# A change to a kernel

A Trainium2 kernel in raw Bass. Each change is traced through the code before it is run; then its result is given, and at the end why.

## The inputs

The reference program's inputs, by name, type and shape:

~~~text
x: float32 [4, 512, 256]
ctx_1024: float32 [4, 512, 256]
g_xattn: float32 [1]
g_ffn: float32 [1]
L0_ffn_gate_w: float32 [16, 256]
L0_ffn_up_w: float32 [16, 1024, 256]
L0_ffn_up_b: float32 [16, 1024]
L0_ffn_gw: float32 [16, 1024, 256]
L0_ffn_gb: float32 [16, 1024]
L0_ffn_down_w: float32 [16, 256, 1024]
L0_ffn_down_b: float32 [16, 256]
L0_ffn_sh_gate_w: float32 [512, 256]
L0_ffn_sh_up_w: float32 [512, 256]
L0_ffn_sh_down_w: float32 [256, 512]
~~~

## The kernel

This version passes the check below. Parts that the changes do not touch are left out, as marked.

~~~python
import concourse.bass as bass
from concourse import mybir
from contextlib import ExitStack
# ... lines 4 to 9 stand in the diff
B, S, D = 4, 512, 256
ST = S // P
NT = B * ST
KC = D // P
NK = 32
W = S // NK
CELL = W + 1
# ... lines 17 to 25 stand in the diff
E_, CAP, F = 16, 256, 1024
FT = F // P
SH = 512
SF = SH // P
NTOK = B * S
HROW = D + E_
SEG = 8
SEGT = NTOK // SEG
def prepare_distances(nc, h):
    ctx = ExitStack()
    with ctx:
        sb = lambda name, shape, dt=F32: ctx.enter_context(nc.sbuf_tensor(name, shape, dt))
        sem = lambda name: ctx.enter_context(nc.semaphore(name))
        X = h["X"]
        C = h["C"]
        ident = h["ident"]
        XN = sb("XN", [P, NT, D])
        CT = sb("CT", [P, KC, B, S])
        XT = sb("XT", [P, KC, B, S])
        XSQ = sb("XSQ", [P, KC, B, S])
        junk = sb("junkA", [P, D])
# ... lines 47 to 50 left out
        bbrow = sb("bbrow", [1, B, S])
        ones = sb("onesA", [P, P])
        d2 = sb("d2", [P, B, S])
# ... lines 54 to 57 left out
        pidx = sb("pidx", [P, 2], I32)
# ... lines 59 to 71 left out
        block = ctx.enter_context(nc.Block())
        dd = h["dd"]
        @block.sync
        def _(sp):
            sp.dma_start(C[:, :, :], h["ctx"].rearrange("b (t p) d -> p (b t) d", p=P)).then_inc(c_in, 16)
            sp.wait_ge(zero_ready, 1)
            sp.dma_start(dd[:, 0:PAD, :], zpad[:, :].rearrange("p (r c) -> p r c", c=CELL)).then_inc(pad_out, 16)
            sp.dma_start(dd[:, PAD + S:DROWS, :], zpad[:, :].rearrange("p (r c) -> p r c", c=CELL)).then_inc(pad_out, 16)
            for it in range(ST):
                sp.wait_ge(w_evA, 2 * (it + 1))
                sp.wait_ge(w_evD, 2 * (it + 1))
                sp.dma_start(dd[:, PAD + it * P:PAD + (it + 1) * P, :], dt_[it % 2][:, :, :]).then_inc(d_out[it % 2], 16)
            sp.wait_ge(d_out0, 32)
            sp.wait_ge(d_out1, 32)
            sp.wait_ge(pad_out, 32)
        @block.gpsimd
        def _(pool):
            nc.gpsimd.memset(ident[:, :], 0.0).then_inc(pch, 1)
            pool.wait_ge(pch, 1)
            nc.gpsimd.affine_select(out=ident[:, :], in_=ident[:, :], compare_op=ALU.not_equal, fill=1.0, base=0,
                                    pattern=[[-1, P]], channel_multiplier=1).then_inc(ident_ready, 1)
            nc.gpsimd.memset(ones[:, :], 1.0).then_inc(ones_ready, 1)
            nc.gpsimd.memset(zpad[:, :], 0.0).then_inc(zero_ready, 1)
            nc.gpsimd.iota(pidx[:, 0:1], pattern=[[0, 1]], base=0, channel_multiplier=1).then_inc(pidx_ready, 1)
        @block.scalar
        def _(act):
            act.dma_start(X[:, :, :], h["x"].rearrange("b (t p) d -> p (b t) d", p=P)).then_inc(x_in, 16)
            act.wait_ge(c_in, 16)
            for i in range(NT):
                nc.scalar.activation(junk[:, :], C[:, i, :], ACT.Square, accum_out=aa[:, i:i + 1]).then_inc(ach, 1)
# ... lines 102 to 104 left out
            for g in range(KC * B):
                act.wait_ge(c_T, g + 1)
                nc.scalar.activation(CT[:, g % KC, g // KC, :], bank[g % 4][:, :], ACT.Copy, scale=-2.0).then_inc(c_Te, 1)
# ... lines 108 to 110 left out
            for it in range(ST):
# ... lines 112 to 116 left out
                for g in (0, 2):
# ... lines 118 to 120 left out
                    nc.scalar.activation(dt_[it % 2][:, :, 1 + 4 * g:5 + 4 * g].rearrange("p i w -> p w i"),
                                         bank[g][:, :].rearrange("p (w i) -> p w i", w=4), ACT.Copy).then_inc(w_evA, 1)
        @block.vector
        def _(dve):
            n = [0]
            def link(ins):
                n[0] += 1
                ins.then_inc(vch, 1)
                dve.wait_ge(vch, n[0])
            nc.vector.memset(lnhalf[:, :], -0.6931471805599453)
            dve.wait_ge(pidx_ready, 1)
# ... lines 132 to 137 stand in the diff
                last = nc.vector.bn_stats(bnst[:, i, :], X[:, i, :])
            link(last)
            for i in range(NT):
                last = nc.vector.bn_aggr(mv[:, i, :], bnst[:, i, :])
            link(last)
            nc.vector.tensor_scalar(out=sd[:, 0, :], in0=mv[:, :, 1], scalar1=EPS, scalar2=None, op0=ALU.add).then_inc(var_ready, 1)
            dve.wait_ge(root_ready, 1)
            dve.wait_ge(var_ready, 1)
            link(nc.vector.reciprocal(sd[:, 2, :], sd[:, 1, :]))
            link(nc.vector.tensor_tensor(out=sd[:, 3, :], in0=sd[:, 0, :], in1=sd[:, 2, :], op=ALU.mult))
            link(nc.vector.tensor_tensor(out=sd[:, 2, :], in0=sd[:, 3, :], in1=sd[:, 1, :], op=ALU.add))
            link(nc.vector.tensor_scalar(out=sd[:, 3, :], in0=sd[:, 2, :], scalar1=0.5, scalar2=None, op0=ALU.mult))
            link(nc.vector.reciprocal(sd[:, 2, :], sd[:, 3, :]))
            for i in range(NT):
                nc.vector.tensor_scalar(out=XN[:, i, :], in0=X[:, i, :], scalar1=mv[:, i, 0:1], scalar2=sd[:, 2, i:i + 1],
                                        op0=ALU.subtract, op1=ALU.mult).then_inc(xn_ready, 1)
# ... lines 154 to 159 left out
            for it in range(ST):
                if it:
                    dve.wait_ge(w_T, 4 * it)
                for b in range(B):
                    dve.wait_ge(d_done, 4 * it + b + 1)
                    nc.vector.tensor_scalar(out=d2[:, b, :], in0=bank[4 + b][:, :], scalar1=aa[:, b * ST + it:b * ST + it + 1],
                                            scalar2=TINY, op0=ALU.add, op1=ALU.max).then_inc(d_evac, 1)
# ... lines 167 to 171 left out
                nc.vector.tensor_tensor(out=root[:, :, :], in0=root[:, :, :], in1=XSQ[:, 0, :, :], op=ALU.add).then_inc(newton, 1)
# ... lines 173 to 181 left out
        def _(pe):
# ... lines 183 to 191 left out
            for g in range(KC * B):
                pe.wait_ge(xn_ready, (g // KC + 1) * ST)
# ... lines 194 to 208 left out
            for it in range(ST):
# ... lines 210 to 220 left out
                rv = root[:, :, :].rearrange("p b (k w) -> p (b k) w", w=W)
                for w in range(W):
                    last = nc.tensor.transpose(bank[w // 4][:, (w % 4) * P:(w % 4 + 1) * P], rv[:, :, w], ident[:, :])
                    if w % 4 == 3:
                        last.then_inc(w_T, 1)
def accumulate_costs(nc, h):
    ctx = ExitStack()
# ... lines 228 to 493 stand in the diff
        sb = lambda name, shape, dt=F32: ctx.enter_context(nc.sbuf_tensor(name, shape, dt))
        sem = lambda name: ctx.enter_context(nc.semaphore(name))
        X, ident, ids = h["X"], h["ident"], h["ids"]
        H = sb("H", [P, NT, D])
        HT = sb("HT", [P, KC, NTOK])
        bnst = sb("bnstR", [P, NT, 6])
        mv = sb("mvR", [P, NT, 2])
        sd = sb("sdR", [P, 4, NT])
        gw = sb("gwR", [E_, D])
        gz = sb("gz", [P, KC, SEG, P])
        swn = sb("swn", [P, 2, SF, D])
        sdn = sb("sdn", [P, KC, SH])
        swT = sb("swT", [P, 2, KC, SH])
        sdT = sb("sdT", [P, SF, D])
        sil = sb("sil", [P, 2, 512])
        hid = sb("hid", [P, 2, SF, 512])
        sout = sb("sout", [P, 2, 2 * D])
        score = sb("score", [P, SEGT])
        scT = sb("scT", [P, 2, P])
        junk = sb("junkR", [P, SEGT])
        T = sb("T", [P, 8])
        bit = sb("bit", [P, 1], I32)
# ... lines 516 to 537 left out
        s_done, s_ready, c_ready, t_done = sem("s_doneR"), sem("s_readyR"), sem("c_readyR"), sem("t_doneR")
# ... lines 539 to 547 left out
        block = ctx.enter_context(nc.Block())
        @block.sync
        def _(sp):
            sp.dma_start(gw[:, :], h["gate_w"]).then_inc(gw_in, 16)
            sp.dma_start(swn[:, 0, :, :], h["sh_gate_w"].rearrange("(t p) d -> p t d", p=P)).then_inc(w_in, 16)
            sp.dma_start(swn[:, 1, :, :], h["sh_up_w"].rearrange("(t p) d -> p t d", p=P)).then_inc(w_in, 16)
            sp.dma_start(sdn[:, :, :], h["sh_down_w"].rearrange("(t p) f -> p t f", p=P)).then_inc(w_in, 16)
            sp.wait_ge(h_ready, NT)
            sp.dma_start(hx[:, 0:D].rearrange("(t p) d -> p t d", p=P), H[:, :, :]).then_inc(hx_out, 16)
            sp.wait_ge(scT_ready, 1)
            hv = hx[:, D:HROW].rearrange("(s f p) e -> p f s e", f=2, p=P)
            for f in range(2):
                sp.dma_start(hv[:, f, :, :], scT[:, f, :].rearrange("p (s e) -> p s e", e=E_)).then_inc(hx_out, 16)
            av = accum.rearrange("(t p) d -> p t d", p=P)
            for n in range(2 * B):
                sp.wait_ge(so_ready, n + 1)
                sp.dma_start(av[:, 2 * n:2 * n + 2, :], sout[:, n % 2, :].rearrange("p (t d) -> p t d", t=2)).then_inc(so_out[n % 2], 16)
            sp.wait_ge(hx_out, 48)
            for i in range(2):
                sp.wait_ge(so_out[i], 16 * B)
        @block.gpsimd
        def _(pool):
            nc.gpsimd.iota(iot[:, :], pattern=[[1, P]], base=0, channel_multiplier=0).then_inc(pch, 1)
            nc.gpsimd.iota(posi[:, 2, 0:1], pattern=[[0, 1]], base=0, channel_multiplier=1).then_inc(pch, 1)
            nc.gpsimd.memset(gz[:, :, :, :], 0.0).then_inc(pch, 1)
            nc.gpsimd.memset(zero[:, :], 0.0).then_inc(pch, 1)
            nc.gpsimd.iota(bit[:, :], pattern=[[0, 1]], base=1 << ROUNDS, channel_multiplier=0).then_inc(pch, 1)
            nc.gpsimd.memset(T[:, :], 0.0).then_inc(pch, 1)
        @block.scalar
        def _(act):
# ... lines 578 to 592 left out
            for g in range(6):
                act.wait_ge(sw_T, g + 1)
                dst = swT[:, g // 2, g % 2, :] if g < 4 else sdT[:, 2 * (g - 4):2 * (g - 4) + 2, :].rearrange("p f d -> p (f d)")
# ... lines 596 to 610 left out
        def _(dve):
            n = [0]
            def link(ins):
                n[0] += 1
                ins.then_inc(vch, 1)
                dve.wait_ge(vch, n[0])
# ... lines 617 to 652 left out
            with dve.Fori(0, ROUNDS) as r:
# ... lines 654 to 658 left out
                nc.vector.tensor_scalar(out=junk[:, :], in0=score[:, :], scalar1=T[:, 1:2], scalar2=0.0, op0=ALU.is_ge, op1=ALU.add,
                                        accum_out=cnt[:, 0:1]).then_inc(t_done, 1)
# ... lines 661 to 666 left out
            nc.vector.tensor_scalar(out=gt[:, :], in0=score[:, :], scalar1=T[:, 0:1], scalar2=0.0, op0=ALU.is_gt, op1=ALU.add,
                                    accum_out=cnt[:, 0:1])
            nc.vector.tensor_scalar(out=eq[:, :], in0=score[:, :], scalar1=T[:, 0:1], scalar2=0.0, op0=ALU.is_equal, op1=ALU.add,
                                    accum_out=cnt[:, 1:2]).then_inc(t_done, 1)
# ... lines 671 to 722 left out
        def _(pe):
# ... lines 724 to 773 left out
            for g in range(6):
                if g >= 2:
                    pe.wait_ge(sw_Te, g - 1)
                for t in range(4):
                    if g < 4:
                        src = swn[:, g // 2, t, (g % 2) * P:(g % 2 + 1) * P]
                    else:
                        src = sdn[:, t % 2, (2 * (g - 4) + t // 2) * P:(2 * (g - 4) + t // 2 + 1) * P]
# ... lines 782 to 806 left out
def run_experts(nc, h):
    ctx = ExitStack()
    with ctx:
        sb = lambda name, shape, dt=F32: ctx.enter_context(nc.sbuf_tensor(name, shape, dt))
        sem = lambda name: ctx.enter_context(nc.semaphore(name))
        two = lambda name: [sem(f"{name}{i}") for i in range(2)]
        ident, ids = h["ident"], h["ids"]
# ... lines 814 to 824 left out
        tr = [ctx.enter_context(nc.psum_tensor(f"tr{i}", [P, 512], F32)) for i in range(3)]
# ... lines 826 to 833 left out
        block = ctx.enter_context(nc.Block())
        NG = 13
        uses = [5, 4, 4]
        WU, WG, WD = 0, FT * D, 2 * FT * D
# ... lines 838 to 846 left out
        def _(sp):
            sp.dma_start(bn[:, 0, :], h["up_b"].rearrange("e (t p) -> (e t) p", p=P)).then_inc(bn_in, 16)
            sp.dma_start(bn[:, 1, :], h["gb"].rearrange("e (t p) -> (e t) p", p=P)).then_inc(bn_in, 16)
            def load(n, k):
                    e = n * 2 + k
                    sp.dma_start(wn[k][:, WU:WG].rearrange("p (o t d) -> p o t d", o=1, t=FT), up_w[:, one(e), :, :]).then_inc(w_in[k], 16)
                    sp.dma_start(wn[k][:, WG:WD].rearrange("p (o t d) -> p o t d", o=1, t=FT), gw[:, one(e), :, :]).then_inc(w_in[k], 16)
                    sp.dma_start(wn[k][:, WD:].rearrange("p (o t f) -> p o t f", o=1, t=KC), dw[:, one(e), :, :]).then_inc(w_in[k], 16)
                    sp.dma_start(db[k][:, :].rearrange("p (o d) -> p o d", o=1), dbv[:, one(e), :]).then_inc(w_in[k], 16)
            for k in range(2):
                load(0, k)
            with sp.Fori(1, PAIRS) as n:
                for k in range(2):
                    sp.wait_ge(tr_done[2], n * 8 + (4 * k - 4))
                    sp.wait_ge(ou[k], n)
                    load(n, k)
        @block.gpsimd
        def _(pool):
# ... lines 865 to 890 left out
        def sources(q, k):
            if q < 8:
                m, kc, hf = q // 4, (q % 4) // 2, q % 2
                base = (WU, WG)[m]
# ... lines 895 to 906 left out
        def _(pe):
# ... lines 908 to 955 left out
        def _(act):
            def take(n, k):
                for q in range(0, NG, 3):
                    act.wait_ge(tr_done[0], n * 10 + (k * 5 + q // 3 + 1))
                    ins = nc.scalar.activation(target(q, k), tr[0][:, :], ACT.Copy)
# ... lines 961 to 983 left out
        def _(dve):
# ... lines 985 to 989 left out
            def hidden(n, k, e):
                for ft in range(FT):
                    dve.wait_ge(s_rdy, n * (2 * FT) + (k * FT + ft + 1))
                    dve.wait_ge(u_done, n * (2 * FT) + (k * FT + ft + 1))
                    col = bass.ds(e * FT + ft, 1) if not isinstance(e, int) else slice(e * FT + ft, e * FT + ft + 1)
                    nc.vector.scalar_tensor_tensor(out=hid[:, ft, :], in0=ups[ft % 2][:, :], scalar=bT[:, 0, col], in1=sil[:, ft % 2, :],
                                                   op0=ALU.add, op1=ALU.mult).then_inc(h_rdy, 1)
            def output(n, k, e):
                dve.wait_ge(o_done, n * 2 + (k + 1))
                dve.wait_ge(so_free[k], n + 1)
                for f in range(2):
                    nc.vector.tensor_tensor(out=tmp[:, f, :], in0=ops[:, f, :], in1=db[k][:, :], op=ALU.add).then_inc(t_rdy, 1)
                dve.wait_ge(t_rdy, n * 4 + (2 * k + 2))
                for f in range(2):
                    col = bass.ds(e + D, 1) if not isinstance(e, int) else slice(e + D, e + D + 1)
# ... lines 1005 to 1022 left out
def finish(nc, h):
    ctx = ExitStack()
    with ctx:
        sem = lambda name: ctx.enter_context(nc.semaphore(name))
        X, tg = h["X"], h["tg"]
        acc = ctx.enter_context(nc.sbuf_tensor("accF", [P, NT, D], F32))
        acc_in = [sem(f"acc_inF{b}") for b in range(B)]
        sums, stored = sem("sumsF"), sem("storedF")
        block = ctx.enter_context(nc.Block())
        av = h["accum"].rearrange("(t p) d -> p t d", p=P)
        ov = h["out"].rearrange("b (t p) d -> p (b t) d", p=P)
        @block.sync
        def _(sp):
            for b in range(B):
                sp.dma_start(acc[:, b * ST:(b + 1) * ST, :], av[:, b * ST:(b + 1) * ST, :]).then_inc(acc_in[b], 16)
            for b in range(B):
                sp.wait_ge(sums, b + 1)
                sp.dma_start(ov[:, b * ST:(b + 1) * ST, :], X[:, b * ST:(b + 1) * ST, :]).then_inc(stored, 16)
            sp.wait_ge(stored, 16 * B)
        @block.vector
        def _(dve):
            for b in range(B):
                dve.wait_ge(acc_in[b], 16)
                r = slice(b * ST, (b + 1) * ST)
                nc.vector.scalar_tensor_tensor(out=X[:, r, :], in0=acc[:, r, :], scalar=tg[:, 1:2], in1=X[:, r, :],
                                               op0=ALU.mult, op1=ALU.add).then_inc(sums, 1)
def build(nc, x, ctx_rows, g_xattn, g_ffn, gate_w, up_w, up_b, gw, gb, down_w, down_b, sh_gate_w, sh_up_w, sh_down_w, out):
    dram = lambda name, shape, dt=F32: nc.dram_tensor(name, shape, dt, kind="Internal").ap()
# ... lines 1051 to 1057 stand in the diff
    with ctx:
# ... lines 1059 to 1065 stand in the diff
        h["ids"] = sb("ids", [P, 2 * E_], I32)
        with ExitStack() as attend:
# ... lines 1068 to 1074 stand in the diff
        route(nc, h)
        run_experts(nc, h)
        finish(nc, h)
_INS = ['x', 'ctx_1024', 'g_xattn', 'g_ffn', 'L0_ffn_gate_w', 'L0_ffn_up_w', 'L0_ffn_up_b', 'L0_ffn_gw', 'L0_ffn_gb',
        'L0_ffn_down_w', 'L0_ffn_down_b', 'L0_ffn_sh_gate_w', 'L0_ffn_sh_up_w', 'L0_ffn_sh_down_w']
_OUT = (B, S, D)
def kernel(**inputs):
    import numpy as np
# ... lines 1083 to 1094 left out
~~~

## The check

Each version is built for the chip and then run in the instruction-level simulator with its race detector on. The run must end, and the outputs must be finite and agree with the reference within bounds. A version can fail by a data race, a semaphore race, a deadlock, NaN or inf, wrong values, a read of memory that it has not written, or a refusal by the build. The simulator fills memory that was never written with NaN and refuses most reads of bytes that still belong to an earlier tile.

## Change 1, to the kernel above

~~~diff
--- before.py
+++ after.py
@@ -4,6 +4,7 @@
 F32 = mybir.dt.float32
 BF16 = mybir.dt.bfloat16
 I32 = mybir.dt.int32
+F16 = mybir.dt.float16
 ALU = mybir.AluOpType
 ACT = mybir.ActivationFunctionType
 P = 128
@@ -17,9 +18,9 @@
 PAD = 32
 STEPS = S + NK
 HALF = 16
-LOOPS = STEPS // (2 * HALF)
+RING = 2 * HALF
+CHUNKS = STEPS // RING
 DROWS = PAD + S + NK
-MROW = 2 * W + 4
 BIG = 1e30
 EPS = 1e-5
 TINY = 1e-18
@@ -132,6 +133,8 @@
             link(nc.vector.tensor_scalar(out=pidx[:, 1:2], in0=pidx[:, 0:1], scalar1=NK - 1, scalar2=None, op0=ALU.bitwise_and))
             link(nc.vector.tensor_scalar(out=bcol[:, 0:1], in0=pidx[:, 1:2], scalar1=0.0, scalar2=BIG, op0=ALU.is_equal, op1=ALU.mult))
             link(nc.vector.tensor_scalar(out=h["first_block"][:, :], in0=pidx[:, 1:2], scalar1=0.0, scalar2=None, op0=ALU.is_equal))
+            link(nc.vector.tensor_scalar(out=h["not_first"][:, :], in0=pidx[:, 1:2], scalar1=0.0, scalar2=None, op0=ALU.not_equal))
+            link(nc.vector.tensor_copy(h["block_id"][:, :], pidx[:, 1:2]))
             link(nc.vector.tensor_scalar(out=h["last_block"][:, :], in0=pidx[:, 1:2], scalar1=float(NK - 1), scalar2=None, op0=ALU.is_equal))
             dve.wait_ge(x_in, 16)
             for i in range(NT):
@@ -228,266 +231,308 @@
     with ctx:
         sb = lambda name, shape, dt=F32: ctx.enter_context(nc.sbuf_tensor(name, shape, dt))
         sem = lambda name: ctx.enter_context(nc.semaphore(name))
-        RING = 2 * HALF
         GR = 4
         dist = [sb(f"dist{i}", [P, HALF * CELL]) for i in range(2)]
         rows = sb("rowsB", [P, RING + 1, CELL])
         upper = sb("upper", [P, RING, CELL])
         left0 = sb("left0", [P, 1])
         isup = sb("isup", [P, GR, W])
-        mring = sb("mring", [P, RING, 3, W], BF16)
-        marks = h["marks"]
-        tch, last_kept = sem("tchB"), sem("last_kept")
+        points = [sb(f"points{i}", [P, W, 2, RING]) for i in range(2)]
+        column = [sb(f"column{i}", [P, W, 2, RING]) for i in range(2)]
+        leave = [sb(f"leave{i}", [P, W, RING]) for i in range(2)]
+        exit_ = sb("exit", [P, W, RING + 1])
+        passed = sb("passed", [P, 2, RING])
+        dexit_ring = [sb(f"dexit_ring{i}", [P, RING]) for i in range(2)]
+        when = sb("when", [P, 2, STEPS])
+        when0 = sb("when0", [P, 2, STEPS])
+        tch, set_up = sem("tchB"), sem("set_upB")
         dist_in = [sem(f"dist_in{i}") for i in range(2)]
         rows_ready = [sem(f"rows_ready{i}") for i in range(2)]
-        marks_ready = [sem(f"marks_ready{i}") for i in range(2)]
-        marks_kept = [sem(f"marks_kept{i}") for i in range(2)]
+        points_ready, first_ready, column_ready = sem("points_ready"), sem("first_ready"), sem("column_ready")
+        leave_ready, leave_kept, exit_ready, exit_kept = sem("leave_ready"), sem("leave_kept"), sem("exit_ready"), sem("exit_kept")
+        dleave, dexit, steps = h["dleave"], h["dexit"], h["steps"]
         dd = h["dd"]
         skew = bass.AP(dd.tensor, dd.offset, [[NK * DROWS * CELL, B], [(DROWS - 1) * CELL, NK], [1, DROWS * CELL]])
         block = ctx.enter_context(nc.Block())
         @block.sync
         def _(sp):
-            with sp.Fori(0, LOOPS) as it:
+            with sp.Fori(0, CHUNKS) as c:
                 for hf in range(2):
-                    sp.wait_ge(rows_ready[hf], it + 1)
-                    sp.dma_start(dist[hf][:, :], skew[:, :, bass.ds((it * RING + (PAD + hf * HALF)) * CELL, HALF * CELL)])\
+                    sp.wait_ge(rows_ready[hf], c + 1)
+                    sp.dma_start(dist[hf][:, :], skew[:, :, bass.ds((c * RING + (PAD + hf * HALF)) * CELL, HALF * CELL)])\
                         .then_inc(dist_in[hf], 16)
-        @block.gpsimd
-        def _(pool):
-            nc.gpsimd.memset(marks[:, STEPS:, :, :], 0.0).then_inc(last_kept, 1)
-        def mark(g, part):
-            lo = g * GR
-            diag, up = rows[:, lo:lo + GR, 0:W], rows[:, lo:lo + GR, 1:CELL]
-            left, m = rows[:, lo + 1:lo + 1 + GR, 0:W], mring[:, lo:lo + GR, :, :]
-            if part == 0:
-                nc.vector.tensor_tensor(out=isup[:, :, :], in0=up, in1=diag, op=ALU.is_lt)
-            if part == 1:
-                nc.vector.tensor_tensor(out=m[:, :, 2, :], in0=left, in1=upper[:, lo:lo + GR, 1:CELL], op=ALU.is_lt)
-            if part == 2:
-                nc.vector.tensor_tensor(out=m[:, :, 1, :], in0=isup[:, :, :], in1=m[:, :, 2, :], op=ALU.is_gt)
-            if part == 3:
-                nc.vector.scalar_tensor_tensor(out=m[:, :, 0, :], in0=isup[:, :, :], scalar=0.5, in1=m[:, :, 2, :],
-                                               op0=ALU.is_lt, op1=ALU.is_gt)
         @block.vector
         def _(dve):
+            def mark(c_par, slot):
+                g, part = (slot // 8 - 1) % (RING // GR), slot % 8
+                lo = g * GR
+                pt = points[1 - c_par if slot < 8 else c_par]
+                diag, up, left = rows[:, lo:lo + GR, 0:W], rows[:, lo:lo + GR, 1:CELL], rows[:, lo + 1:lo + 1 + GR, 0:W]
+                out = lambda s: pt[:, :, s, lo:lo + GR].rearrange("p w t -> p t w")
+                if part == 0:
+                    nc.vector.tensor_tensor(out=isup[:, :, :], in0=up, in1=diag, op=ALU.is_lt)
+                if part == 1:
+                    nc.vector.tensor_tensor(out=out(0), in0=left, in1=upper[:, lo:lo + GR, 1:CELL], op=ALU.is_lt)
+                if part == 3:
+                    nc.vector.scalar_tensor_tensor(out=out(1), in0=isup[:, :, :], scalar=0.5, in1=out(0), op0=ALU.is_lt, op1=ALU.is_gt)
+            def leave_block(c, c_par, slot):
+                x = (slot - 8) % 64
+                pt = points[1 - c_par if slot >= 8 else c_par]
+                w, part = x // 4, x % 4
+                if x == 0:
+                    dve.wait_ge(exit_kept, c + 1)
+                    nc.vector.tensor_tensor(out=dexit_ring[c_par][:, :], in0=exit_[:, W - 1, 1:RING + 1], in1=exit_[:, W - 1, 0:RING], op=ALU.subtract)
+                    nc.vector.tensor_copy(exit_[:, :, 0], exit_[:, :, RING])
+                elif x == 2:
+                    dve.wait_ge(first_ready, c + 1)
+                    col = column[1 - c_par]
+                    nc.vector.tensor_tensor_scan(out=exit_[:, 0, 1:RING + 1], data0=col[:, 0, 0, :], data1=col[:, 0, 1, :],
+                                                 initial=exit_[:, 0, 0:1], op0=ALU.max, op1=ALU.max)
+                elif w >= 1 and part == 0:
+                    src = exit_[:, w - 1, 1:RING + 1]
+                    nc.vector.tensor_tensor(out=passed[:, :, :], in0=pt[:, w, :, :],
+                                            in1=bass.AP(src.tensor, src.offset, [list(src.ap[0]), [-1, 2], [1, RING]]), op=ALU.mult)
+                elif w >= 1 and part == 2:
+                    nc.vector.tensor_tensor_scan(out=exit_[:, w, 1:RING + 1], data0=passed[:, 0, :], data1=passed[:, 1, :],
+                                                 initial=exit_[:, w, 0:1], op0=ALU.max, op1=ALU.max)
+            def leave_column(c, c_par, slot):
+                x = (slot - 17) % 64
+                new, old = (1 - c_par, c_par) if slot >= 17 else (c_par, 1 - c_par)
+                if x % 4:
+                    return
+                if x == 0:
+                    dve.wait_ge(column_ready, c + 1)
+                    dve.wait_ge(leave_kept, c + 1)
+                w = x // 4
+                nc.vector.tensor_tensor_scan(out=leave[new][:, w, :], data0=column[new][:, w, 0, :], data1=column[new][:, w, 1, :],
+                                             initial=leave[old][:, w, RING - 1:RING], op0=ALU.max, op1=ALU.max)
+            def aside(c, c_par, slot):
+                mark(c_par, slot)
+                if slot == 5:
+                    nc.vector.tensor_copy(rows[:, 0, :], rows[:, RING, :])
+                leave_block(c, c_par, slot)
+                leave_column(c, c_par, slot)
+            from_left = [(p - 1) % NK for p in range(NK)]
+            def chunk(c, c_par):
+                dve.sem_clear(tch)
+                for u in range(RING):
+                    hf = u // HALF
+                    cur, prev = rows[:, u + 1, :], rows[:, u if u else RING, :]
+                    shuffle = nc.vector.stream_shuffle(left0[:, :], prev[:, W:CELL], from_left)
+                    if u % HALF == 0:
+                        shuffle.then_inc(rows_ready[1 - hf], 1)
+                    if u == 3:
+                        shuffle.then_inc(points_ready, 1)
+                    if u == 5:
+                        shuffle.then_inc(exit_ready, 1)
+                    if u == 8:
+                        shuffle.then_inc(leave_ready, 1)
+                    nc.vector.tensor_tensor(out=upper[:, u, 1:CELL], in0=prev[:, 0:W], in1=prev[:, 1:CELL], op=ALU.min).then_inc(tch, 1)
+                    aside(c, c_par, 2 * u)
+                    if u % HALF == 0:
+                        dve.wait_ge(dist_in[hf], c * 16 + 16)
+                    dve.wait_ge(tch, 2 * u + 1)
+                    nc.vector.tensor_tensor_scan(out=cur, data0=upper[:, u, :], data1=dist[hf][:, (u % HALF) * CELL:(u % HALF + 1) * CELL],
+                                                 initial=left0[:, :], op0=ALU.min, op1=ALU.add).then_inc(tch, 1)
+                    aside(c, c_par, 2 * u + 1)
+                    dve.wait_ge(tch, 2 * u + 2)
             nc.vector.memset(rows[:, :, :], BIG)
+            for i in range(2):
+                nc.vector.memset(points[i][:, :, :, :], 0.0)
+                nc.vector.memset(leave[i][:, :, :], 0.0)
+            nc.vector.memset(exit_[:, :, :], 0.0)
             nc.vector.memset(upper[:, :, :], BIG).then_inc(tch, 1)
             dve.wait_ge(tch, 1)
             nc.vector.tensor_scalar(out=rows[:, RING, 0:1], in0=h["first_block"][:, :], scalar1=-BIG, scalar2=BIG,
                                     op0=ALU.mult, op1=ALU.add).then_inc(tch, 1)
             dve.wait_ge(tch, 2)
+            dve.wait_ge(set_up, 4)
             dve.sem_inc(rows_ready[0], 1)
-            from_left = [(p - 1) % NK for p in range(NK)]
-            with dve.Fori(0, LOOPS) as it:
-                dve.sem_clear(tch)
-                for u in range(RING):
-                    hf = u // HALF
-                    cur, prev = rows[:, u + 1, :], rows[:, u if u else RING, :]
-                    g = (u // GR - 1) % (RING // GR)
-                    shuffle = nc.vector.stream_shuffle(left0[:, :], prev[:, W:CELL], from_left)
-                    if u % HALF == 0:
-                        shuffle.then_inc(rows_ready[1 - hf], 1)
-                    if u % HALF == 2 * GR:
-                        shuffle.then_inc(marks_ready[1 - hf], 1)
-                    nc.vector.tensor_tensor(out=upper[:, u, 1:CELL], in0=prev[:, 0:W], in1=prev[:, 1:CELL], op=ALU.min).then_inc(tch, 1)
-                    if u % HALF == GR:
-                        dve.wait_ge(marks_kept[hf], it + 1)
-                    if u % GR in (0, 2):
-                        mark(g, (0, None, 3)[u % GR])
-                    if u % HALF == 0:
-                        dve.wait_ge(dist_in[hf], it * 16 + 16)
-                    dve.wait_ge(tch, 2 * u + 1)
-                    nc.vector.tensor_tensor_scan(out=cur, data0=upper[:, u, :], data1=dist[hf][:, (u % HALF) * CELL:(u % HALF + 1) * CELL],
-                                                 initial=left0[:, :], op0=ALU.min, op1=ALU.add).then_inc(tch, 1)
-                    if u % GR < 2:
-                        mark(g, 1 + u % GR)
-                    if u == 2:
-                        nc.vector.tensor_copy(rows[:, 0, :], rows[:, RING, :])
-                    dve.wait_ge(tch, 2 * u + 2)
-            for part in range(4):
-                mark(RING // GR - 1, part)
-                nc.vector.tensor_copy(left0[:, :], rows[:, 0, 0:1]).then_inc(tch, 1)
-                dve.wait_ge(tch, 2 * RING + part + 1)
-            nc.vector.tensor_copy(left0[:, :], rows[:, 0, 0:1]).then_inc(marks_ready[1], 1)
+            with dve.Fori(0, CHUNKS // 2) as n:
+                for c_par in range(2):
+                    chunk(n * 2 + c_par, c_par)
+            chunk(CHUNKS - 1, 0)
+            dve.sem_clear(tch)
+            n = 0
+            for c in (CHUNKS, CHUNKS + 1):
+                for slot in range(64):
+                    if c == CHUNKS + 1 and slot > 13:
+                        break
+                    if c == CHUNKS and slot < 8 or slot % 4 == 1 or slot % 2 == 0:
+                        before = n
+                        if c == CHUNKS:
+                            aside(c, c % 2, slot)
+                        else:
+                            leave_block(c, c % 2, slot) if slot <= 8 else None
+                            leave_column(c, c % 2, slot)
+                        n += 1
+                        tick = nc.vector.tensor_copy(left0[:, :], rows[:, 0, 0:1])
+                        tick.then_inc(tch, 1)
+                        dve.wait_ge(tch, n)
+                        if slot == 4:
+                            dve.sem_inc(points_ready, 1) if c == CHUNKS else None
+                        if slot == 8:
+                            dve.sem_inc(exit_ready, 1)
+                        if slot == 14 and c == CHUNKS or slot == 13 and c == CHUNKS + 1:
+                            dve.sem_inc(leave_ready, 1)
         @block.scalar
         def _(act):
-            for hf in range(2):
-                act.sem_inc(marks_kept[hf], 1)
-            with act.Fori(0, LOOPS) as it:
-                for hf in range(2):
-                    act.wait_ge(marks_ready[hf], it + 1 + hf)
-                    nc.scalar.activation(marks[:, bass.ds(it * RING + hf * HALF, HALF), :, :].rearrange("p r m w -> p (r m w)"),
-                                         mring[:, hf * HALF:(hf + 1) * HALF, :, :].rearrange("p r m w -> p (r m w)"), ACT.Copy)\
-                        .then_inc(marks_kept[hf], 1)
+            act.sem_inc(exit_kept, 4)
+            with act.Fori(0, CHUNKS // 2) as n:
+                for c_par in range(2):
+                    act.wait_ge(exit_ready, n * 2 + (c_par + 3))
+                    nc.scalar.activation(dexit[:, bass.ds(n * (2 * RING) + c_par * RING, RING)], dexit_ring[c_par][:, :], ACT.Copy).then_inc(exit_kept, 1)
+            act.wait_ge(exit_ready, CHUNKS + 2)
+            nc.scalar.activation(dexit[:, (CHUNKS - 1) * RING:], dexit_ring[0][:, :], ACT.Copy).then_inc(exit_kept, 1)
+        @block.gpsimd
+        def _(pool):
+            nc.gpsimd.iota(steps[:, :], pattern=[[1, STEPS]], base=0, channel_multiplier=0,
+                           allow_small_or_imprecise_dtypes=True).then_inc(set_up, 1)
+            nc.gpsimd.memset(column[1][:, :, :, :], 0.0).then_inc(set_up, 1)
+            pool.wait_ge(set_up, 2)
+            nc.gpsimd.tensor_scalar(out=when[:, 0, :], in0=steps[:, :], scalar1=0.0, scalar2=None, op0=ALU.add).then_inc(set_up, 1)
+            nc.gpsimd.tensor_scalar(out=when[:, 1, :], in0=steps[:, :], scalar1=-0.75, scalar2=None, op0=ALU.add).then_inc(set_up, 1)
+            pool.wait_ge(set_up, 4)
+            nc.gpsimd.tensor_scalar(out=when0[:, :, :], in0=when[:, :, :], scalar1=h["not_first"][:, :], scalar2=None, op0=ALU.mult).then_inc(set_up, 1)
+            pool.wait_ge(set_up, 5)
+            pool.sem_inc(first_ready, 1)
+            pool.sem_inc(column_ready, 1)
+            pool.sem_inc(leave_kept, 2)
+            def entries(c, c_par):
+                pool.wait_ge(points_ready, c + 2)
+                at = lambda tab: tab[:, :, bass.ds(c * RING, RING)]
+                nc.gpsimd.tensor_tensor(out=column[c_par][:, 0, :, :], in0=points[c_par][:, 0, :, :], in1=at(when0), op=ALU.mult).then_inc(first_ready, 1)
+                nc.gpsimd.tensor_tensor(out=column[c_par][:, 1:W, :, :], in0=points[c_par][:, 1:W, :, :],
+                                        in1=at(when).unsqueeze(1).to_broadcast([P, W - 1, 2, RING]), op=ALU.mult).then_inc(column_ready, 1)
+            def keep(c, c_par):
+                pool.wait_ge(leave_ready, c + 3)
+                new, old = leave[c_par], leave[1 - c_par]
+                nc.gpsimd.tensor_tensor(out=dleave[:, :, bass.ds(c * RING + (RING + 1), RING - 1)], in0=new[:, :, 1:RING], in1=new[:, :, 0:RING - 1],
+                                        op=ALU.subtract)
+                nc.gpsimd.tensor_tensor(out=dleave[:, :, bass.ds(c * RING + RING, 1)], in0=new[:, :, 0:1], in1=old[:, :, RING - 1:RING],
+                                        op=ALU.subtract).then_inc(leave_kept, 1)
+            with pool.Fori(0, CHUNKS // 2) as n:
+                for c_par in range(2):
+                    entries(n * 2 + c_par, c_par)
+                    keep(n * 2 + (c_par - 1), 1 - c_par)
+            entries(CHUNKS - 1, 0)
+            keep(CHUNKS - 2, 1)
+            keep(CHUNKS - 1, 0)
 def trace_path(nc, h):
     ctx = ExitStack()
     with ctx:
         sb = lambda name, shape, dt=F32: ctx.enter_context(nc.sbuf_tensor(name, shape, dt))
         sem = lambda name: ctx.enter_context(nc.semaphore(name))
-        marks = h["marks"]
-        SLOT = HALF + 2
-        gives = [sb(f"gives{i}", [P, SLOT, MROW], BF16) for i in range(2)]
-        lefts = [sb(f"lefts{i}", [P, SLOT, MROW], BF16) for i in range(2)]
-        on = sb("on", [P, 2 * HALF, MROW], BF16)
-        given = sb("given", [P, MROW])
-        kz = sb("kz", [P, 2])
-        tch, ini = sem("tchC"), sem("iniC")
-        slot_ready = [sem(f"slot_ready{i}") for i in range(2)]
-        half_done = [sem(f"half_done{i}") for i in range(2)]
-        om_out = [sem(f"om_out{i}") for i in range(2)]
-        om = h["om"]
-        skew = bass.AP(om.tensor, om.offset, [[NK * DROWS * MROW, B], [(DROWS - 1) * MROW, NK], [1, DROWS * MROW]])
+        dleave, dexit, steps = h["dleave"], h["dexit"], h["steps"]
+        step1 = sb("step1", [P, STEPS])
+        junk = sb("junkC", [P, STEPS])
+        last, not_last = h["last_block"], sb("not_last", [P, 1])
+        entry = sb("entry", [P, 1])
+        found = sb("found", [P, 2])
+        at = sb("at", [P, W + 1])
+        ati = sb("ati", [P, W + 1], I32)
+        atf = sb("atf", [P, W + 1])
+        span = sb("span", [P, 2, W], F16)
+        tch, span_ready, span_out = sem("tchC"), sem("span_ready"), sem("span_out")
         block = ctx.enter_context(nc.Block())
-        def pairs(row, first, gap, n):
-            return bass.AP(row.tensor, row.offset + first, [list(row.ap[0]), [2, n], [gap, 2]])
-        def back(row):
-            return bass.AP(row.tensor, row.offset + 2 * W + 1, [list(row.ap[0]), [-1, 2 * W]])
         @block.vector
         def _(dve):
             n = [0]
             def link(ins):
                 n[0] += 1
-                ins.then_inc(ini, 1)
-                dve.wait_ge(ini, n[0])
-            nc.vector.tensor_scalar(out=kz[:, 0:1], in0=h["first_block"][:, :], scalar1=1.0, scalar2=None, op0=ALU.mult)
-            link(nc.vector.tensor_scalar(out=kz[:, 1:2], in0=h["first_block"][:, :], scalar1=-1.0, scalar2=1.0, op0=ALU.mult, op1=ALU.add))
-            for m, (s, op) in enumerate(((1, ALU.mult), (0, ALU.max), (1, ALU.mult))):
-                link(nc.vector.tensor_scalar(out=marks[:, 0:STEPS, m, 0], in0=marks[:, 0:STEPS, m, 0], scalar1=kz[:, s:s + 1],
-                                             scalar2=None, op0=op))
-            link(nc.vector.memset(marks[:, STEPS - 1, :, :], 0.0))
-            link(nc.vector.memset(marks[:, STEPS - 1:STEPS + 1, 1, W - 1:W], 1.0))
-            for i in range(2):
-                nc.vector.memset(gives[i][:, :, :], 0.0)
-                last = nc.vector.memset(lefts[i][:, :, :], 1.0)
-            nc.vector.memset(given[:, :], 0.0)
-            link(last)
-            link(nc.vector.memset(on[:, :, :], 0.0))
-            link(nc.vector.tensor_copy(on[:, 0, 2 * W:2 * W + 1], h["last_block"][:, :]))
-            last_init = n[0]
-            h["init_count"] = last_init
-            from_right = [(p + 1) % NK for p in range(NK)]
-            dve.sem_inc(half_done[1], 1)
-            with dve.Fori(0, LOOPS) as it:
+                ins.then_inc(tch, 1)
+                dve.wait_ge(tch, n[0])
+            def look(out, steps_, e, table):
+                link(nc.vector.scalar_tensor_tensor(out=junk[:, :], in0=steps_, scalar=e, in1=table, op0=ALU.is_le, op1=ALU.mult, accum_out=out))
+            nc.vector.memset(entry[:, :], float(STEPS - 1))
+            nc.vector.tensor_scalar(out=not_last[:, :], in0=last[:, :], scalar1=-1.0, scalar2=1.0, op0=ALU.mult, op1=ALU.add)
+            link(nc.vector.tensor_scalar(out=step1[:, :], in0=steps[:, :], scalar1=1.0, scalar2=None, op0=ALU.add))
+            look(found[:, 0:1], step1[:, :], entry[:, :], dexit[:, :])
+            link(nc.vector.tensor_scalar(out=dexit[:, :], in0=dexit[:, :], scalar1=not_last[:, :], scalar2=None, op0=ALU.mult))
+            link(nc.vector.scalar_tensor_tensor(out=dexit[:, 0:1], in0=found[:, 0:1], scalar=last[:, :], in1=dexit[:, 0:1], op0=ALU.mult, op1=ALU.add))
+            from_right = [min(k + 1, NK - 1) for k in range(NK)]
+            with dve.Fori(0, NK - 1) as _:
                 dve.sem_clear(tch)
-                k = 0
-                for u in reversed(range(2 * HALF)):
-                    hf, r = u // HALF, u % HALF
-                    cur, prev = on[:, u, :], on[:, (u + 1) % (2 * HALF), :]
-                    if r == HALF - 1:
-                        dve.wait_ge(slot_ready[hf], 3 * it + 3)
-                        dve.wait_ge(om_out[hf], 16 * it + 16)
-                        nc.vector.tensor_copy(kz[:, 0:1], kz[:, 1:2])
-                        nc.vector.stream_shuffle(gives[hf][:, 1:HALF + 1, 2 * W], gives[hf][:, 2:HALF + 2, 0], from_right)
-                        nc.vector.stream_shuffle(lefts[hf][:, 0:HALF, 2 * W + 1], lefts[hf][:, 1:HALF + 1, 1], from_right).then_inc(tch, 1)
-                        k += 1
-                        dve.wait_ge(tch, k)
-                    shuffle = nc.vector.stream_shuffle(cur[:, 2 * W + 2:2 * W + 3], prev[:, 2:3], from_right)
-                    if r == HALF - 1:
-                        shuffle.then_inc(half_done[1 - hf], 1)
-                    here = bass.AP(prev.tensor, prev.offset + 2, [list(prev.ap[0]), [2, W + 1], [0, 2]])
-                    nc.vector.tensor_tensor(out=pairs(given[:, :], 0, 3, W + 1), in0=pairs(gives[hf][:, r + 1, :], 0, 3, W + 1), in1=here,
-                                            op=ALU.mult).then_inc(tch, 1)
-                    k += 1
-                    dve.wait_ge(tch, k)
-                    nc.vector.tensor_tensor_scan(out=back(cur), data0=back(lefts[hf][:, r, :]), data1=back(given[:, :]),
-                                                 initial=cur[:, 2 * W + 2:2 * W + 3], op0=ALU.mult, op1=ALU.add).then_inc(tch, 1)
-                    k += 1
-                    dve.wait_ge(tch, k)
-            nc.vector.memset(given[:, :], 0.0).then_inc(half_done[0], 1)
-        @block.scalar
-        def _(act):
-            act.wait_ge(ini, 9)
-            with act.Fori(0, LOOPS) as it:
-                for hf in (1, 0):
-                    act.wait_ge(half_done[hf], it + 1)
-                    mk = marks[:, bass.ds((it * -(2 * HALF)) + ((LOOPS - 1) * 2 * HALF + hf * HALF), SLOT), :, :]
-                    nc.scalar.activation(gives[hf][:, :, 0:2 * W:2], mk[:, :, 0, :], ACT.Copy).then_inc(slot_ready[hf], 1)
-                    nc.scalar.activation(gives[hf][:, :, 3:2 * W + 3:2], mk[:, :, 1, :], ACT.Copy).then_inc(slot_ready[hf], 1)
-                    nc.scalar.activation(lefts[hf][:, :, 1:2 * W + 1:2], mk[:, :, 2, :], ACT.Copy).then_inc(slot_ready[hf], 1)
+                nc.vector.stream_shuffle(entry[:, :], found[:, 0:1], from_right).then_inc(tch, 1)
+                dve.wait_ge(tch, 1)
+                nc.vector.scalar_tensor_tensor(out=junk[:, :], in0=step1[:, :], scalar=entry[:, :], in1=dexit[:, :], op0=ALU.is_le,
+                                               op1=ALU.mult, accum_out=found[:, 0:1]).then_inc(tch, 1)
+                dve.wait_ge(tch, 2)
+            dve.sem_clear(tch)
+            n[0] = 0
+            link(nc.vector.tensor_scalar(out=entry[:, :], in0=entry[:, :], scalar1=not_last[:, :], scalar2=None, op0=ALU.mult))
+            link(nc.vector.scalar_tensor_tensor(out=entry[:, :], in0=last[:, :], scalar=float(STEPS - 1), in1=entry[:, :], op0=ALU.mult, op1=ALU.add))
+            link(nc.vector.tensor_scalar(out=at[:, W:W + 1], in0=entry[:, :], scalar1=-1.0, scalar2=None, op0=ALU.add))
+            for w in reversed(range(W)):
+                look(at[:, w:w + 1], steps[:, :], at[:, w + 1:w + 2], dleave[:, w, RING:])
+            link(nc.vector.tensor_copy(ati[:, :], at[:, :]))
+            link(nc.vector.tensor_copy(atf[:, :], ati[:, :]))
+            link(nc.vector.tensor_tensor(out=at[:, :], in0=at[:, :], in1=atf[:, :], op=ALU.subtract))
+            link(nc.vector.scalar_tensor_tensor(out=at[:, :], in0=at[:, :], scalar=4.0, in1=atf[:, :], op0=ALU.mult, op1=ALU.add))
+            nc.vector.tensor_scalar(out=span[:, 0, :], in0=at[:, 0:W], scalar1=h["block_id"][:, :], scalar2=None, op0=ALU.subtract)
+            nc.vector.tensor_scalar(out=span[:, 1, :], in0=atf[:, 1:W + 1], scalar1=h["block_id"][:, :], scalar2=None, op0=ALU.subtract)\
+                .then_inc(span_ready, 1)
         @block.sync
         def _(sp):
-            for hf in range(2):
-                sp.sem_inc(om_out[hf], 16)
-            with sp.Fori(0, LOOPS) as it:
-                for hf in (1, 0):
-                    sp.wait_ge(half_done[hf], it + 2)
-                    sp.dma_start(skew[:, :, bass.ds(it * -(2 * HALF * MROW) + (PAD + (LOOPS - 1) * 2 * HALF + hf * HALF) * MROW, HALF * MROW)],
-                                 on[:, hf * HALF:(hf + 1) * HALF, :].rearrange("p r c -> p (r c)")).then_inc(om_out[hf], 16)
-            for hf in range(2):
-                sp.wait_ge(om_out[hf], 16 * LOOPS + 16)
+            sp.wait_ge(span_ready, 1)
+            sp.dma_start(h["spans"].rearrange("s p w -> p s w"), span[:, :, :]).then_inc(span_out, 16)
+            sp.wait_ge(span_out, 16)
 def align(nc, h):
     ctx = ExitStack()
     with ctx:
         sb = lambda name, shape, dt=F32: ctx.enter_context(nc.sbuf_tensor(name, shape, dt))
         sem = lambda name: ctx.enter_context(nc.semaphore(name))
         X, C = h["X"], h["C"]
-        rows = [sb(f"rows{i}", [P, P, MROW], BF16) for i in range(2)]
+        span = sb("spanD", [P, 2, B * S], F16)
+        begun = sb("begun", [P, 2, B * S], F16)
         path = sb("path", [P, ST, B * S])
-        identb = h["identb"]
+        row = sb("row_id", [P, ST])
         g = sb("gD", [P, 2])
         tg = h["tg"]
-        tp = [ctx.enter_context(nc.psum_tensor(f"pD{i}", [P, 8 * P], BF16)) for i in range(4)]
-        acc = [ctx.enter_context(nc.psum_tensor(f"aD{i}", [P, 2 * D], F32)) for i in range(4)]
-        rows_in = [sem(f"rows_in{i}") for i in range(2)]
-        ib, t_done, evA, evD, g_in, tg_ready = sem("ib"), sem("t_doneD"), sem("evAD"), sem("evDD"), sem("g_in"), sem("tg_ready")
-        sums, x1_ready = sem("sums"), sem("x1_ready")
+        acc = [ctx.enter_context(nc.psum_tensor(f"aD{i}", [P, 2 * D], F32)) for i in range(8)]
+        span_in, row_ready, g_in, tg_ready = sem("span_in"), sem("row_ready"), sem("g_in"), sem("tg_ready")
+        begun_ready, path_ready, sums = sem("begun_ready"), sem("path_ready"), sem("sums")
         block = ctx.enter_context(nc.Block())
         @block.sync
         def _(sp):
+            sv = h["spans"].rearrange("s p w -> (s p w)")
+            sp.dma_start(span[:, :, :].rearrange("p s j -> p (s j)"), bass.AP(sv.tensor, sv.offset, [[0, P], [1, 2 * B * S]])).then_inc(span_in, 16)
             sp.dma_start(g[:, 0:1], bass.AP(h["g_xattn"].tensor, h["g_xattn"].offset, [[0, P], [1, 1]])).then_inc(g_in, 16)
             sp.dma_start(g[:, 1:2], bass.AP(h["g_ffn"].tensor, h["g_ffn"].offset, [[0, P], [1, 1]])).then_inc(g_in, 16)
-            for it in range(ST):
-                if it >= 2:
-                    sp.wait_ge(t_done, 2 * (it - 1))
-                sp.dma_start(rows[it % 2][:, :, :], h["om"][:, PAD + it * P:PAD + (it + 1) * P, :]).then_inc(rows_in[it % 2], 16)
-        @block.tensor
-        def _(pe):
-            pe.wait_ge(ib, 1)
-            for it in range(ST):
-                pe.wait_ge(rows_in[it % 2], 16 * (it // 2 + 1))
-                for half in range(2):
-                    n = 2 * it + half
-                    if n >= 4:
-                        pe.wait_ge((evA, evD)[half], n // 2 - 1)
-                    for w in range(8):
-                        last = nc.tensor.transpose(tp[n % 4][:, w * P:(w + 1) * P], rows[it % 2][:, :, 2 * (8 * half + w) + 2], identb[:, :])
-                    last.then_inc(t_done, 1)
-            pe.wait_ge(evA, ST)
-            pe.wait_ge(evD, ST)
-            for b in range(B):
-                for jp in range(2):
-                    n = 2 * b + jp
-                    if n >= 4:
-                        pe.wait_ge(x1_ready, 2 * (n - 3))
-                    for j in range(2):
-                        jt = 2 * jp + j
-                        for it in range(ST):
-                            last = nc.tensor.matmul(acc[n % 4][:, j * D:(j + 1) * D], path[:, it, b * S + jt * P:b * S + (jt + 1) * P],
-                                                    C[:, b * ST + it, :], start=(it == 0), stop=(it == ST - 1))
-                    last.then_inc(sums, 1)
-        def evacuate(eng, n):
-            it, half = n // 2, n % 2
-            dst = path[:, it, :].rearrange("p (k w) -> p w k", w=W)[:, 8 * half:8 * half + 8, :]
-            return eng(dst, tp[n % 4][:, :].rearrange("p (w k) -> p w k", w=8))
+        @block.gpsimd
+        def _(pool):
+            nc.gpsimd.iota(row[:, :], pattern=[[P, ST]], base=0, channel_multiplier=1, allow_small_or_imprecise_dtypes=True).then_inc(row_ready, 1)
         @block.scalar
         def _(act):
             act.wait_ge(g_in, 32)
             nc.scalar.activation(tg[:, :], g[:, :], ACT.Tanh).then_inc(tg_ready, 1)
-            for it in range(ST):
-                act.wait_ge(t_done, 2 * it + 1)
-                evacuate(lambda o, i: nc.scalar.activation(o, i, ACT.Copy), 2 * it).then_inc(evA, 1)
         @block.vector
         def _(dve):
-            nc.vector.tensor_copy(identb[:, :], h["ident"][:, :]).then_inc(ib, 1)
+            dve.wait_ge(row_ready, 1)
+            dve.wait_ge(span_in, 16)
             for it in range(ST):
-                dve.wait_ge(t_done, 2 * it + 2)
-                evacuate(nc.vector.tensor_copy, 2 * it + 1).then_inc(evD, 1)
+                nc.vector.tensor_scalar(out=begun[:, it % 2, :], in0=span[:, 0, :], scalar1=row[:, it:it + 1], scalar2=None, op0=ALU.is_le).then_inc(begun_ready, 1)
+                dve.wait_ge(begun_ready, it + 1)
+                nc.vector.scalar_tensor_tensor(out=path[:, it, :], in0=span[:, 1, :], scalar=row[:, it:it + 1], in1=begun[:, it % 2, :],
+                                               op0=ALU.is_ge, op1=ALU.mult).then_inc(path_ready, 1)
             dve.wait_ge(tg_ready, 1)
             for n in range(2 * B):
                 dve.wait_ge(sums, n + 1)
                 for j in range(2):
-                    nc.vector.scalar_tensor_tensor(out=X[:, 2 * n + j, :], in0=acc[n % 4][:, j * D:(j + 1) * D], scalar=tg[:, 0:1],
-                                                   in1=X[:, 2 * n + j, :], op0=ALU.mult, op1=ALU.add).then_inc(x1_ready, 1)
+                    nc.vector.scalar_tensor_tensor(out=X[:, 2 * n + j, :], in0=acc[n][:, j * D:(j + 1) * D], scalar=tg[:, 0:1],
+                                                   in1=X[:, 2 * n + j, :], op0=ALU.mult, op1=ALU.add)
+        @block.tensor
+        def _(pe):
+            for n in range(2 * B):
+                b, jp = n // 2, n % 2
+                for j in range(2):
+                    jt = 2 * jp + j
+                    for it in range(ST):
+                        if n == 0 and j == 0:
+                            pe.wait_ge(path_ready, it + 1)
+                        last = nc.tensor.matmul(acc[n][:, j * D:(j + 1) * D], path[:, it, b * S + jt * P:b * S + (jt + 1) * P],
+                                                C[:, b * ST + it, :], start=(it == 0), stop=(it == ST - 1))
+                last.then_inc(sums, 1)
 def route(nc, h):
     ctx = ExitStack()
     with ctx:
@@ -1051,7 +1096,7 @@
     h = dict(x=x, ctx=ctx_rows, g_xattn=g_xattn, g_ffn=g_ffn, gate_w=gate_w, up_w=up_w, up_b=up_b, gw=gw, gb=gb, down_w=down_w,
              down_b=down_b, sh_gate_w=sh_gate_w, sh_up_w=sh_up_w, sh_down_w=sh_down_w, out=out)
     h["dd"] = dram("distances", (P, DROWS, CELL))
-    h["om"] = dram("on_path", (P, DROWS, MROW), BF16)
+    h["spans"] = dram("spans", (2, P, W), F16)
     h["hx"] = dram("token_rows", (NTOK, HROW))
     h["accum"] = dram("ffn_sum", (NTOK, D))
     ctx = ExitStack()
@@ -1059,7 +1104,8 @@
         sb = lambda name, shape, dt=F32: ctx.enter_context(nc.sbuf_tensor(name, shape, dt))
         h["X"] = sb("X", [P, NT, D])
         h["ident"] = sb("ident", [P, P])
-        h["identb"] = sb("identb", [P, P], BF16)
+        h["block_id"] = sb("block_id", [P, 1])
+        h["not_first"] = sb("not_first", [P, 1])
         h["first_block"] = sb("first_block", [P, 1])
         h["last_block"] = sb("last_block", [P, 1])
         h["tg"] = sb("tg", [P, 2])
@@ -1068,7 +1114,9 @@
             h["C"] = attend.enter_context(nc.sbuf_tensor("C", [P, NT, D], F32))
             prepare_distances(nc, h)
             with ExitStack() as walk:
-                h["marks"] = walk.enter_context(nc.sbuf_tensor("marks", [P, STEPS + 2, 3, W], BF16))
+                h["dleave"] = walk.enter_context(nc.sbuf_tensor("dleave", [P, W, RING + STEPS], F32))
+                h["dexit"] = walk.enter_context(nc.sbuf_tensor("dexit", [P, STEPS], F32))
+                h["steps"] = walk.enter_context(nc.sbuf_tensor("steps", [P, STEPS], F32))
                 accumulate_costs(nc, h)
                 trace_path(nc, h)
             align(nc, h)
~~~

### Trace

1. Hunks in order.
 - F16 is added; LOOPS/MROW give way to RING=32 and CHUNKS=544//32=17.
 - prepare_distances gains writes of `not_first` and `block_id`.
 - accumulate_costs is rebuilt. VectorE writes points, exit_, leave and dexit_ring; GpSimd writes column and dleave; ScalarE writes dexit. New semaphores are points_ready, first_ready, column_ready, leave_ready, leave_kept, exit_ready, exit_kept and set_up.
 - trace_path becomes table look-ups on dleave/dexit that write `span` and store it to DRAM `spans`.
 - align rebuilds `path` by comparison and uses eight PSUM tensors.
 - build swaps `om`/`identb`/`marks` for `spans`, `block_id`, `not_first`, `dleave`, `dexit` and `steps`.

2. New small names. `not_first` and `block_id` are written through `link(...)`, which waits on each, inside prepare_distances. They are read only in later blocks, and `pidx[:, 1:2]` is linked before them. The writers exist under those names.

3. Space. dleave is 16*576*4 = 36864 bytes per partition. points and column are 8192 each, when and when0 4352 each, leave 4096, and X and C 16384 each. The sum stays far below the limit. In align, `acc` is eight tensors of 512 fp32, one 2 KiB bank each, so exactly eight banks.

4. The main recurrence. `sem_clear(tch)` comes after the wait for 2u+2 = 64 of the previous chunk, so no tch wait is pending. Within u, upper takes tch to 2u+1 and the scan takes it to 2u+2, each waited. dist_in is waited at 16(c+1) before each half. This part has the old shape.

5. Do marks read finished rows? Slots 0..3 finish group 7 of chunk c-1 (rows 28..32, upper 28..31), while u=0 and u=1 write rows 1 and 2. Group 0 runs from slot 8 and reads rows 0..4; row 0 is copied at slot 5 and row 4 was written at u=3. isup is written at slot 0 and read at slot 3, and out(0) is written at slot 1 and read at slot 3, with tch waits between. Consistent.

6. points and column between VectorE and GpSimd. `entries(c)` waits `points_ready, c + 2`, met by the shuffle at u=3 of chunk c+1, after slot 3 of that chunk. For c=16 it needs 18: seventeen chunks plus the tail's `sem_inc` at slot 4. points[c_par] is next written at slot 9 of chunk c+2. Before that, chunk c+1 slot 17 waited column_ready >= c+2, which includes entries(c). column[c_par] is overwritten by entries(c), from chunk c+1 u=3 on, while its last VectorE reader (chunk c-2's data) ends at slot 13 of chunk c. All ordered.

7. exit and dexit. At chunk c slot 8 dexit_ring[c_par] gets chunk c-2, after waiting exit_kept >= c+1. The initial 4 plus ScalarE steps 0..c-4 make c+1, so the old content (chunk c-4) has been copied. ScalarE step c waits exit_ready >= c+3, met at u=5 of chunk c+2. The last step needs 19 = 17 + 2 tail increments. Counts agree.

8. leave and leave_kept: same question for the two `leave` buffers. leave_column at chunk c, slot 17 on, writes chunk c-1 into `leave[1 - c_par]`, after `dve.wait_ge(leave_kept, c + 1)`. `keep(k)` waits `leave_ready, k + 3`, met by the shuffle at u=8 of chunk k+2, and reads two buffers: `new = leave[c_par]`, and `old[:, :, RING - 1:RING]` with `old = leave[1 - c_par]`. So keep(c-2), released at chunk c u=8, reads the last column of the very buffer that chunk c begins to overwrite at slot 17 (u=8, after the scan).

9. What does the wait cover? GpSimd adds 2 at the start, and keep(-1), keep(0), ... add one each, so keep(k) complete gives k+4. The value c+1 stands for keep(c-3), not keep(c-2), which would need c+2.
 - c=0: wait for 1, met by the initial 2; keep(-1) is not released yet.
 - c=1: wait for 2, met by the initial 2 alone. keep(-1) waits leave_ready >= 2, met at chunk 1 u=8, and reads leave[0][:, :, 31]. VectorE at slot 17 of chunk 1 writes leave[0][:, 0, 0:32].
 - c=8: wait for 9, which is keep(5). keep(6) reads leave[1][:, :, 31] while slot 17 writes leave[1].
 - c=16: wait for 17, keep(13); keep(14) reads leave[1], and slot 17 writes leave[1].

10. Could another wait order it? At slot 17 VectorE also waits column_ready >= c+1, which is entries(c-1). On GpSimd `entries(n * 2 + c_par, c_par)` stands before `keep(n * 2 + (c_par - 1), ...)`, so entries(c-1) precedes keep(c-2) and proves nothing about it. first_ready is likewise from entries. dist_in comes from DMA. exit_kept comes from ScalarE. The next leave_kept wait is a chunk later. Nothing orders keep(c-2)'s read of `old` before VectorE's write. The release at u=8 and the overwrite at the end of u=8 are one scan apart, so they can truly overlap, and a late read would also give a wrong difference in the first column of the chunk.

11. Tail. At slot 5 of c=17, `tensor_copy(rows[:, 0, :], rows[:, RING, :])` is followed by a leave scan and then the tick `tensor_copy(left0[:, :], rows[:, 0, 0:1])`, with no semaphore between. The Trainium skill's VectorE page says the pipeline drain does not make a same-engine read-after-write safe, though it also reports that one intervening operation removed the stale read. It is a second, weaker race candidate, later in time. The tail's marks at slots 9, 17 and so on scribble on points[1], which holds chunk 15 and is no longer needed; leave_block there reads points[0].

12. trace_path and align. Each look-up is linked. In the Fori, tch is cleared after wait 2, and found/entry are waited at 1 and 2. span has one wait on span_ready = 1 from the last of two in-order writers. In align, span_in is 16 before use, path_ready is waited for it+1 during n=0, j=0, and the two groups in a bank run one after another on disjoint columns with start on the first of each, so no open group is broken. begun alternates two slots with waits. g_in waits for the full 32. No fault appears here.

13. Weighing. The operands look legal for their engines: GpSimd touches SBUF only, and ScalarE and VectorE write fp32 or SBUF. The unprotected overwrite of `leave` by VectorE against GpSimd's read of `old` is present in every chunk from 1 and is unordered on every schedule. It comes before the tail's hazard and before any output is compared. The forecast is a data race on leave, first at chunk 1.

Verdict before the run: it fails with a data race (chance of passing: 5 in 100).

### Result

The version read memory that it had not written, or went out of bounds.

~~~text
RuntimeError: Attempt to read data for sbuf tensor column0 (id: 46) accessed memory that's potentially conflicting with
  - XSQ (line 38, 
~~~

## Trying a fix

The message names `column0`, id 46; `XSQ` and line 38 belong to the earlier tensor whose bytes it may overlap, and the rest is cut. In chunk 0, slot 1, `leave_column` gets x=48 and w=12; because the slot is below 17, `new` is 0, so the scan reads `column[0][:, 12]`. The change's setup clears only `column[1]`, and `entries(0)` waits for two `points_ready`, the second given in chunk 1. A repair must zero `column[0]` before chunk 0; VectorE's setup does so in program order without altering `set_up`. `points`, `leave` and `exit_` are already cleared. Two separate order slips are mended too: steps 8 to 10's wait must count keep(c-2), hence c+2, and step 11's tick should read the long finished row `RING`.

~~~diff
--- before.py
+++ after.py
@@ -303,5 +303,5 @@
                 if x == 0:
                     dve.wait_ge(column_ready, c + 1)
-                    dve.wait_ge(leave_kept, c + 1)
+                    dve.wait_ge(leave_kept, c + 2)
                 w = x // 4
                 nc.vector.tensor_tensor_scan(out=leave[new][:, w, :], data0=column[new][:, w, 0, :], data1=column[new][:, w, 1, :],
@@ -342,4 +342,5 @@
                 nc.vector.memset(leave[i][:, :, :], 0.0)
             nc.vector.memset(exit_[:, :, :], 0.0)
+            nc.vector.memset(column[0][:, :, :, :], 0.0)
             nc.vector.memset(upper[:, :, :], BIG).then_inc(tch, 1)
             dve.wait_ge(tch, 1)
@@ -367,5 +368,5 @@
                             leave_column(c, c % 2, slot)
                         n += 1
-                        tick = nc.vector.tensor_copy(left0[:, :], rows[:, 0, 0:1])
+                        tick = nc.vector.tensor_copy(left0[:, :], rows[:, RING, 0:1])
                         tick.then_inc(tch, 1)
                         dve.wait_ge(tch, n)
~~~

The four early scans of chunk 0 then read zeros and leave zeros. No space is added. The stronger wait needs 2 at chunk 0, the initial count; at chunk c it needs keep(c-2), released at u=8 before slot 17; in the tail it needs 19, keep(15), released at slot 14. No cycle appears. The risk is a further fault that the early stop hid, in the tail, the look-ups or the build of the path. Chance of passing: 83 in 100.

The patched version failed with a data race.

~~~text
RaceCondition: Single-core race (core 0)
WRITE(exit) without proper synchronization with prior op READ(exit) which is DVE instruction #152, but this WRITE is only synchronized with DVE instructions through #148.
Prior Instruction I-730 : DVE TensorTensor wait:S[exit_kept]>=R[DVE_tmp_727] out=[dt.float32@dexit_ring0_set:[[32, 128], [1, 32]]] in=[dt.float32@exit_set+496:[[528, 128], [1, 32]], dt.float32@exit_set+495:[[528, 128], [1, 32]]] op=AluOpType.subtract 
Current Instruction I-731 : DVE TensorCopy out=[dt.float32@exit_set:[[528, 128], [33, 16]]] in=[dt.float32@exit_set+32:[[528, 128], [33, 16]]] 
Prior Instruction Traceback:
  File
~~~

### A second try, on top of the first

The `column0` refusal is gone; a fault that it hid now shows. In `leave_block` at x==0, I-730, DVE #152, subtracts two views of `exit_[:, W - 1, :]`: offset 495 is 15*33, so it reads column 0. I-731, the next copy, writes column 0 of all sixteen rows, 495 included, while VectorE is synchronized only through #148. The change put both in slot 8 with no wait between. The traceback is cut. A repair must order that one element's write after the subtract and before w=15 reads it. Rows 0 to W-2 can be copied in slot 8, since their bytes end at 494. Row W-1 can wait for slot 10: scan u=4 carries the tick that follows the subtract. The other printed slots show no such pair.

~~~diff
--- before.py
+++ after.py
@@ -283,6 +283,7 @@
                     dve.wait_ge(exit_kept, c + 1)
                     nc.vector.tensor_tensor(out=dexit_ring[c_par][:, :], in0=exit_[:, W - 1, 1:RING + 1], in1=exit_[:, W - 1, 0:RING], op=ALU.subtract)
-                    nc.vector.tensor_copy(exit_[:, :, 0], exit_[:, :, RING])
+                    nc.vector.tensor_copy(exit_[:, 0:W - 1, 0], exit_[:, 0:W - 1, RING])
                 elif x == 2:
+                    nc.vector.tensor_copy(exit_[:, W - 1, 0:1], exit_[:, W - 1, RING:RING + 1])
                     dve.wait_ge(first_ready, c + 1)
                     col = column[1 - c_par]
~~~

Slot 10 follows the wait for tch 10, which covers the subtract, and the next use of row W-1 comes at slot 4 of the following chunk. The first scan still finds its carry from slot 8. In the tail, each slot ends with a waited tick, and the last slot 8 needs no further carry. No semaphore count changes. What remains is a later race or wrong values that this stop hid. Chance of passing: 82 in 100.

The patched version passed the check.

The pass confirms that zeroing `column[0]` and splitting the carry copy together cure both reported faults; the patched version was not run on a chip. The waits of `c + 2` on `leave_kept` and the tick's row `RING` were never tested alone, so neither is proven. No part of the change is given up. The second forecast's "at slot 4" is false: slot 4 uses row W-2, and row W-1 is next used at slot 6. Its 494 is also an element offset, not a byte offset.

## Why change 1 failed

The rule that decides the first fault is the check's own: it refuses most reads of bytes that still belong to an earlier tile. Before the change there was no `column`; `mark` filled each group of `mring` before ScalarE copied it, and its wrapped first group read `rows` and `upper`, both preset to `BIG`. Zeros are the intended empty start.

A chip would likely be harmed by the first fault (not run): the stale maximum g in `leave[0][:, 12:16, 31]` seeds chunk 1's scan through `initial=leave[old][:, w, RING - 1:RING]`, and the summed differences in `dleave` can then be off by up to g, unless it happens to be 0.

The second rule is that the race detector does not take program order on VectorE as order between a read and a later overwrite; a semaphore count raised by the read itself, or by a later compute instruction of that engine, must be waited for first, or an explicit drain must stand between them. Harm on a chip from that pair is not shown.

The trace in hindsight. Step 6 missed the first fault. The order that it found holds, but it did not ask whether the first read has any write before it. It matched `entries(c)` against the last reader of the buffer's earlier contents, "ends at slot 13 of chunk c", and wrote "All ordered". It never put c = 0 there: chunk c-2 does not exist then, yet slots 1, 5, 9 and 13 still scan `column[0]`. Comparing `column[1]` in the lone memset with `else (c_par, 1 - c_par)` in `leave_column` would have shown it.

Step 7 followed `dexit_ring` between engines and counted its semaphores rightly, but did not set the subtract's read of `exit_` against the copy on the next line of the same engine.

Step 13 is false in calling the `leave` race the first fault: the refused read comes in chunk 0, that race in chunk 1. The count in step 9 holds. No run shows that race, nor the tail read of `rows[:, 0, 0:1]` that step 11 doubted; the patched version mends both places, untested alone.

To carry over. When a loop is rebuilt as a software pipeline over two buffers, run its first trip with real indices, and for each buffer find the write that precedes the wrapped-around work of a chunk that does not exist. A wait placed only at the start of a group does not cover its leftover slots in the first trip. Then pair the instructions inside each slot too: for this race detector, an overwrite that follows a compute instruction's read on the same engine must come after a wait for a count raised by that read or by a later compute instruction of the engine, or after an explicit drain.
